# A change to a kernel

A Trainium2 kernel in raw Bass. Each change is traced through the code before it is run; then its result is given, and at the end why.

## The inputs

From the reference program:

~~~python
kernel_name = 'mk_audio_tower_d1_tok_audfeat1024_r4_3d906a'
~~~

The reference program's inputs, by name, type and shape:

~~~text
x: float32 [32, 750, 256]
L0_tok_W1: float32 [256, 256, 12]
L0_tok_b1: float32 [256]
L0_tok_W2: float32 [256, 256, 12]
L0_tok_b2: float32 [256]
L0_tok_gamma: float32 [256]
L0_tok_beta: float32 [256]
L0_tok_adpfactor: float32 []
L0_attn_Wq: float32 [256, 256]
L0_attn_bq: float32 [256]
L0_attn_Wk: float32 [256, 256]
L0_attn_bk: float32 [256]
L0_attn_Wv: float32 [256, 256]
L0_attn_bv: float32 [256]
L0_attn_Wo: float32 [256, 256]
L0_attn_bo: float32 [256]
L0_attn_m: float32 [16]
L0_ffn_w_gate: float32 [768, 256]
L0_ffn_w_up: float32 [768, 256]
L0_ffn_w_down: float32 [256, 768]
~~~

## The kernel

This version passes the check below. Parts that the changes do not touch are left out, as marked.

~~~python
import math
from collections import namedtuple
from contextlib import ExitStack
import concourse.bass as bass
from concourse import mybir
F32, F32R = mybir.dt.float32, mybir.dt.float32r
I16, U16, I32 = mybir.dt.int16, mybir.dt.uint16, mybir.dt.int32
ACT = mybir.ActivationFunctionType
ALU = mybir.AluOpType
RMAX = bass.bass_isa.ReduceOp.max
AXX, XY = mybir.AxisListType.X, mybir.AxisListType.XY
PASSES = ((0, 0), (0, 1), (1, 0))
B, L, D, KC = 32, 750, 256, 12
PAD = (KC - 2) // 2
N = (L + 2 * PAD - KC) // 2 + 1
CH = D // 128
J = KC // 2
TAPS = 3
GRP = J // TAPS
NW = 2 * CH * GRP
NF = 5
SL = N // 3 + 1
XL = 3 * SL + 2
OFF = (PAD + 1) // 2, PAD // 2
T, TOK = 3, N // 3
# ... lines 26 to 28 left out
POS = 1, 2, 0, 3, 4
# ... lines 30 to 34 left out
NTOK = B * N
# ... lines 36 to 39 left out
def wait(eng, sem, count):
    if not isinstance(count, int) or count > 0:
        eng.wait_ge(sem, count)
H_RING = 6
EVEN = TOK // 16 * 16
def token_rows(eng, dst, src, sem):
    eng.dma_start(dst[0:EVEN], src[0:EVEN]).then_inc(sem, 16)
    eng.dma_start(dst[EVEN:TOK], src[EVEN:TOK]).then_inc(sem, 16)
# ... lines 48 to 50 left out
    def cut(self, name, shape, dt=F32):
        tile = self.nc.alloc_sbuf_tensor_at(name, shape, dt, offset=self.at)
        size = math.prod(shape[1:]) * (2 if dt == I16 else 4)
        self.at += (size + 31) // 32 * 32
        return tile[:]
# ... lines 56 to 59 left out
class AttentionPrep:
    def __init__(self, nc, ctx, a, dram, cuts, hole):
        def sem(name):
            return ctx.enter_context(nc.semaphore(name))
# ... lines 64 to 76 left out
        self.xn3T = hole.cut("xn3T", [128, 2, CH, N])
# ... lines 78 to 81 left out
    def load_weights(self, sp):
        sp.sem_inc(self.arena_free, 1)
        for i, name in enumerate(("WqT", "WkT", "WvT")):
            sp.dma_start(self.qkv_w_raw[:, :, i * D:(i + 1) * D], self.a[name]).then_inc(self.qkv_in, 16)
    def load(self, sp):
        sp.dma_start(self.m_rep, self.a["m_rep"]).then_inc(self.consts_in, 16)
        sp.dma_start(self.wo, self.a["WoT"]).then_inc(self.consts_in, 16)
        for i, name in enumerate(("bq", "bk", "bv")):
# ... lines 90 to 93 left out
    def scalar(self, act):
        act.wait_ge(self.qkv_in, 16 * 3)
        act.activation(self.qkv_w[0], self.qkv_w_raw, ACT.Copy).then_inc(self.qkv_w_hi, 1)
# ... lines 97 to 99 left out
    def vector(self, dve):
        dve.wait_ge(self.qkv_w_hi, 1)
        dve.tensor_tensor(self.qkv_w[1], self.qkv_w_raw, self.qkv_w[0].bitcast(F32), ALU.subtract).then_inc(self.qkv_w_lo, 1)
    def gpsimd(self, pool):
        pool.wait_ge(self.arena_free, 1)
        for tile, value in ((self.ident, 0.0), (self.block_ones, 1.0), (self.neg_half, -0.5), (self.eps, LN_EPS),
                            (self.n_base, float(N))):
# ... lines 107 to 125 left out
class WeightQuantiser:
    def __init__(self, nc, ctx, a, cuts):
        def sem(name):
            return ctx.enter_context(nc.semaphore(name))
# ... lines 130 to 138 left out
    def load(self, sp):
        for i, (name, _r, _i) in enumerate(self.mats):
# ... lines 141 to 173 left out
def conv_tower(nc, ctx, a, dram, arena, work, bank, rstd_all, shift_all):
    used = []
    def sem(name):
        used.append(ctx.enter_context(nc.semaphore(name)))
        return used[-1]
# ... lines 179 to 181 left out
    x_raw = work.cut("x_raw", [128, 2, 2, XL])
    stream = work.cut("stream", [128, 2, NF, SL])
    s_part = [work.cut(f"s_part{p}", [128, 2, 2, NF, SL], F32R) for p in range(2)]
    bias12 = work.cut("bias12", [128, 2 * D])
    g_raw = Arena(nc, work.at)
    gamma_beta = work.cut("gamma_beta", [128, 2, D])
    gamma, beta = gamma_beta[:, 0], gamma_beta[:, 1]
    y_raw = Arena(nc, work.at)
    y = work.cut("y", [128, T, 2 * D])[0:TOK]
    z, gate = y[:, :, 0:D], y[:, :, D:2 * D]
    h_raw = Arena(nc, work.at)
    h = work.cut("h", [128, 2, T, D])[0:TOK]
    small, at = work.cut("small", [128, 64]), [0]
# ... lines 195 to 202 left out
    w_bufs = [at.cut(f"w_raw{i}", [128, TAPS, 2 * D]) for i, at in enumerate((*raw_at, h_raw))]
# ... lines 204 to 211 left out
        sem(x) for x in ("w_ends_ready", "w_signs", "w_twos", "w_hi", "w_lo", "eyes_set"))
    zeros_set, x_in = sem("zeros_set"), [sem(f"x_in{i}") for i in range(2)]
    diff_ready, stream_ready, mix_ready, s_hi, s_lo = (
        sem(x) for x in ("diff_ready", "stream_ready", "mix_ready", "s_hi", "s_lo"))
# ... lines 216 to 237 left out
    def sync(sp):
        def load_w(w):
# ... lines 240 to 243 left out
            for k, name in enumerate(("W1T", "W2T")):
                sp.dma_start(w_raw[w][:, :, k * D:(k + 1) * D], a[name][:, w]).then_inc(w_in[i], 16)
        def load_x(k):
            b, c = divmod(k, CH)
            wait(sp, stream_ready, k - 1)
            for ph in range(2):
                sp.dma_start(x_raw[:, k % 2, ph, OFF[ph]:OFF[ph] + N], a["xT"][:, b, c, ph]).then_inc(x_in[k % 2], 16)
# ... lines 251 to 259 left out
        for i, name in enumerate(("gamma", "beta")):
# ... lines 261 to 275 left out
    def scalar(act):
        for dst, src in ((bias12[:, 0:D], a["b1"]), (bias12[:, D:2 * D], a["b2"]), (adp, a["adp"])):
            act.dma_start(dst, src.rearrange("(o n) -> o n", o=1).broadcast_to([dst.shape[0], src.shape[0]])
                          ).then_inc(consts_in, 16)
        def high(k):
# ... lines 281 to 286 left out
            act.activation(s_part[0][:, k % 2], stream[:], ACT.Copy).then_inc(s_hi, 1)
        for w in range(NW):
# ... lines 289 to 292 left out
            act.activation(conv_w[0][:, w, 0::NF - 1], ends(raw), ACT.Copy).then_inc(w_hi, 1)
            act.wait_ge(w_signs, 2 * w + 2)
            act.activation(conv_w[0][:, w, 1:3], w_sum, ACT.Copy).then_inc(w_hi, 1)
            act.wait_ge(w_twos, w + 1)
            act.activation(conv_w[0][:, w, 3], two_bank(w)[:], ACT.Copy).then_inc(w_hi, 1)
# ... lines 298 to 315 left out
    def gpsimd(pool):
# ... lines 317 to 324 left out
        def streams(k):
            pool.wait_ge(x_in[k % 2], 32 * (k // 2 + 1))
            wait(pool, s_lo, k)
            for f, p, q, op in ((3, 3, 1, ALU.subtract), (1, 1, 2, ALU.add), (2, 1, 2, ALU.subtract),
                                (0, 2, 0, ALU.subtract), (4, 4, 2, ALU.subtract)):
# ... lines 330 to 333 left out
            pool.tensor_tensor(stream[:, :, 1], stream[:, :, 3], stream[:, :, 1], ALU.subtract).then_inc(stream_ready, 1)
# ... lines 335 to 384 left out
    def scale_rows(dve, n):
        dve.wait_ge(mv_ready[0], T * (n + 1))
        for t in range(T):
            dve.scalar_tensor_tensor(z[:, t], z[:, t], mv[0][:, t, 0:1], gamma[0:TOK], ALU.subtract, ALU.mult
# ... lines 389 to 401 left out
    def vector(dve):
        dve.memset(x_raw[:], 0.0).then_inc(zeros_set, 1)
        def mix(k):
            dve.wait_ge(diff_ready, k + 1)
            t = stream[:, :, 3]
            dve.scalar_tensor_tensor(stream[:, :, 0], t, 0.5, stream[:, :, 0], ALU.mult, ALU.subtract)
            dve.scalar_tensor_tensor(stream[:, :, 2], stream[:, :, 2], 3.0, t, ALU.mult, ALU.add)
            dve.scalar_tensor_tensor(stream[:, :, 4], t, -2.0, stream[:, :, 4], ALU.mult, ALU.add).then_inc(mix_ready, 1)
        def low(k):
            dve.wait_ge(s_hi, k + 1)
            dve.tensor_tensor(s_part[1][:, k % 2], stream[:], s_part[0][:, k % 2].bitcast(F32), ALU.subtract
                              ).then_inc(s_lo, 1)
        for w in range(NW):
# ... lines 415 to 421 left out
            dve.tensor_tensor(w_minus, w_ends, raw[:, 1], ALU.subtract).then_inc(w_signs, 1)
            dve.wait_ge(w_hi, 3 * w + 1)
            dve.tensor_tensor(conv_w[1][:, w, 0::NF - 1], ends(raw), conv_w[0][:, w, 0::NF - 1].bitcast(F32), ALU.subtract
# ... lines 425 to 427 left out
            dve.tensor_tensor(conv_w[1][:, w, 1:3], w_sum, conv_w[0][:, w, 1:3].bitcast(F32), ALU.subtract
                              ).then_inc(w_lo, 1)
            dve.wait_ge(w_hi, 3 * w + 3)
            dve.tensor_tensor(conv_w[1][:, w, 3], two_bank(w)[:], conv_w[0][:, w, 3].bitcast(F32), ALU.subtract
# ... lines 432 to 454 left out
    def tensor(pe):
        def product(s, c, w, i, first, last):
            ph, grp = w // GRP % 2, w % GRP
            for j, (a_, b_) in enumerate(PASSES):
                mm = pe.matmul(conv_bank(s, i)[0:TOK], s_part[a_][:, c, ph, POS[i], grp:grp + TOK],
                               conv_w[b_][:, w, POS[i]], start=(first and j == 0), stop=(last and j == 2))
            return mm
        def twice(w):
            if w < NW:
                pe.wait_ge(w_in[RAW_OF[w]], 32 * (RAW_OF[:w].count(RAW_OF[w]) + 1))
                wait(pe, w_lo, 3 * (w - (8 - NF) + 1))
                for k in range(TAPS):
                    mm = pe.matmul(two_bank(w)[:], eyes[:, k], w_raw[w][:, k], start=(k == 0), stop=(k == TAPS - 1))
                mm.then_inc(w_twos, 1)
        pe.wait_ge(eyes_set, TAPS)
        for w in range(2):
            twice(w)
        for s in range(B):
            for c in range(CH):
                ws = range(2 * GRP * c, 2 * GRP * (c + 1))
                pe.wait_ge(s_lo, CH * s + c + 1)
                if s == 0:
                    for w in ws:
                        pe.wait_ge(w_lo, 3 * (w + 1))
                        for i in range(NF):
                            mm = product(s, c, w, i, w == 0, w == NW - 1)
                            if w == NW - 1:
                                mm.then_inc(comp_done, 1)
                        twice(w + 2)
                    if c == 0:
                        mm.then_inc(first_done, 1)
                    continue
                for i in range(NF):
                    use = NF * s + i - 8
                    if c == 0 and use >= 0:
                        pe.wait_ge(out_sum, SUMS * (use // NF) + FREED[use % NF])
                    for w in ws:
                        mm = product(s, c, w, i, w == 0, w == NW - 1)
                    if c == 1:
                        mm.then_inc(comp_done, 1)
                if c == 0:
                    mm.then_inc(first_done, 1)
    def finished(eng, n):
        eng.wait_ge(out_sum, SUMS * n)
    def dead_weights(eng, halves):
        if halves == 1:
            eng.wait_ge(first_done, B)
        else:
            eng.wait_ge(comp_done, NF * B)
    def stored(eng, n):
        eng.wait_ge(h_stored[n % 2], 32 * (n // 2 + 1))
    def normed(eng, n):
        eng.wait_ge(shift_ready, n + 1)
    return ConvPrograms(sync, last_store, scalar, sigmoid_gate, sigmoid_z, gpsimd, inv_std, vector, take_last, shift, gate_norm,
                        scale_rows, silu_norm, tensor, finished, dead_weights, stored, normed, [s.num for s in used])
def attention(nc, ctx, dram, x_max, prep, quant, conv, near, work, bank, weights, x_rows, x_in, rstd_all, shift_all):
    used = []
    def sem(name):
        used.append(ctx.enter_context(nc.semaphore(name)))
        return used[-1]
    NH3 = T * 2 * HEADS
    qkv_w, wo, bias_qkv, ident, head_mask = prep.qkv_w, prep.wo, prep.bias_qkv, prep.ident, prep.head_mask
    neg_half, eps, h, h_in, bias_o, qk, v, qk_sq, xn3T = (
        prep.neg_half, prep.eps, prep.h, prep.h_in, prep.bias_o, prep.qk, prep.v, prep.qk_sq, prep.xn3T)
    def row_tile(name, shape):
        return work.cut(name, shape)[0:TOK]
# ... lines 521 to 529 stand in the diff
    neg_mean = row_tile("neg_mean", [128, T])
    var_eps, rstd, shift = row_tile("a_var_eps", [128, T]), row_tile("a_rstd", [128, 2, T]), row_tile("a_shift", [128, 2, T])
    x_amax, x_amax1 = work.cut("x_amax", [128, B]), work.cut("x_amax1", [128, 1])
    XNT, QT = bank[0:2], bank[0:2]
    QK = bank[2], bank[4], bank[5]
    V01, V2, MWO, HEADM = bank[3], bank[6], bank[7], bank[5]
    XN3T = bank[2], bank[4]
    ATT = bank[3], bank[6]
    xn_ready, h_bo_ready = sem("xn_ready"), sem("h_bo_ready")
    all_reduced = sem("all_reduced")
    xnT_done, xnT_hi, xnT_lo = sem("xnT_done"), sem("xnT_hi"), sem("xnT_lo")
# ... lines 541 to 548 stand in the diff
    xn3T_done, xn3T_ready, x_amax_ready = sem("xn3T_done"), sem("xn3T_ready"), sem("x_amax_ready")
    h2_stored, xn3T_stored = [sem(f"h2_stored{i}") for i in range(2)], [sem(f"xn3T_stored{i}") for i in range(2)]
    def steps(run, last=4):
        for s in range(B + last):
            run(s, s % 2, lambda k, s=s: 0 <= s - k < B)
    def stored(par, count):
        return 8 * (count - par)
    def moved(par, count):
        return 16 * (count - par)
    block = ctx.enter_context(nc.Block())
    @block.sync
    def _(sp):
        conv.sync(sp)
        conv.dead_weights(sp, 1)
        prep.load_weights(sp)
        for n in range(3):
            conv.stored(sp, n)
            token_rows(sp, h[:, n], dram["h"][n], h_in[n])
        prep.load(sp)
        conv.dead_weights(sp, 2)
        quant.load(sp)
        conv.last_store(sp)
        def load_h(n):
            conv.stored(sp, n)
            token_rows(sp, h[:, n % H_RING], dram["h"][n], h_in[n % H_RING])
        def run(s, par, has):
            n = s + 2
            if 3 <= n < B:
                wait(sp, h2_ready, 2 * (n - H_RING + 1))
                load_h(n)
            if s == B + 2:
                sp.wait_ge(headm_done, B)
                for i in range(2):
                    sp.wait_ge(xn3T_stored[i], 16 * ROWS_RING)
                for n in range(ROWS_RING):
                    sp.dma_start(x_rows[:, n], dram["xn3T"][:, :, n * FT:(n + 1) * FT]).then_inc(x_in[n], 16)
            if has(4):
                m = s - 4
                sp.wait_ge(h2_ready, 2 * m + 2)
                token_rows(sp, dram["h2"][m:m + 1].rearrange("b p t d -> p (b t) d"), h2[:, par], h2_stored[par])
            if has(5):
                m, mp = s - 5, 1 - par
                sp.wait_ge(xn3T_ready, 2 * m + 2)
                sp.dma_start(dram["xn3T"][:, :, m * N:(m + 1) * N], xn3T[:, mp]).then_inc(xn3T_stored[mp], 16)
        steps(run, 5)
        for par in range(2):
            sp.wait_ge(h2_stored[par], 16 * B)
            sp.wait_ge(xn3T_stored[par], 8 * B)
    @block.scalar
    def _(act):
        conv.scalar(act)
        prep.scalar(act)
        def normalise(n):
            act.wait_ge(h_in[n % H_RING], 32 * (n // H_RING + 1))
            conv.normed(act, n)
            wait(act, xnT_done, 2 * (n - 1))
            for t in range(T):
                act.activation(xn[:, n % 2, t], h[:, n % H_RING, t], ACT.Identity, scale=rstd_all[:, n, t:t + 1],
                               bias=shift_all[:, n, t:t + 1]).then_inc(xn_ready, 1)
# ... lines 608 to 619 stand in the diff
                for c in range(CH):
                    act.wait_ge(xnT_done, 2 * s + c + 1)
                    act.activation(xnT[0][par][:, c], XNT[c][:, 0:N], ACT.Copy).then_inc(xnT_hi, 1)
            if s == 0:
                conv.sigmoid_z(act, B - 1)
            if 0 < s < 3:
                normalise(s + 1)
            if s > B and has(3):
                combined(s - 3)
            if s == B + 2:
                weights.scalar(act, 0)
            if has(4):
                m = s - 4
                act.wait_ge(shift_ready, m + 1)
                wait(act, xn3T_done, 2 * (m - 1))
                for t in range(T):
                    act.activation(xn3[:, par, t], h2[:, par, t], ACT.Identity, scale=rstd[:, par, t:t + 1],
                                   bias=shift[:, par, t:t + 1]).then_inc(xn3_ready, 1)
            if has(1):
                n, np_ = s - 1, 1 - par
                wait(act, norm2_ready, 4 * n)
                for t in range(T):
                    act.wait_ge(qk_ready, 3 * n + t + 1)
                    act.activation(qk_sq[:, t], qk[:, np_, t], ACT.Square).then_inc(sq_ready, 1)
            if s == B + 2:
                weights.scalar(act, 1)
            if s <= B and has(3):
                combined(s - 3)
            if s > B and has(2):
                queries(s - 2, par)
            if has(4):
                m = s - 4
                wait(act, xn3T_stored[par], stored(par, m))
                wait(act, x_amax_ready, m - 1)
                for c in range(CH):
                    act.wait_ge(xn3T_done, 2 * m + c + 1)
                    act.activation(xn3T[:, par, c], XN3T[c][:, 0:N], ACT.Copy).then_inc(xn3T_ready, 1)
            if has(1):
                n = s - 1
                act.wait_ge(norm2_ready, 4 * n + 4)
                act.activation(nr[:], norm2[:], ACT.Sqrt).then_inc(root_ready, 1)
            if s <= B and has(2):
                queries(s - 2, par)
            if 3 <= s and s + 1 < B:
                normalise(s + 1)
        for n in range(2):
            normalise(n)
        prep.exponents(act)
        conv.sigmoid_gate(act, B - 1)
        steps(run)
    @block.gpsimd
    def _(pool):
        conv.gpsimd(pool)
        prep.gpsimd(pool)
        pool.wait_ge(prep.consts_in, 16 * 6)
        def run(s, par, has):
            if has(0):
                pool.wait_ge(xn_ready, T * s + T)
                rows = h[:, s % H_RING]
                pool.tensor_tensor(rows, rows, bias_o[0:TOK, None, :].broadcast_to([TOK, T, D]), ALU.add
                                   ).then_inc(h_bo_ready, 1)
            if s == 0:
                conv.inv_std(pool, 0, B - 1)
            if has(1):
                n, np_ = s - 1, 1 - par
                pool.wait_ge(inv_ready, n + 1)
                rows = qk[:, np_].rearrange("p t (h e) -> p (t h) e", e=HD)
                pool.tensor_tensor(rows, rows, inv_norm[:, np_, :, None].broadcast_to([TOK, NH3, HD]), ALU.mult
# ... lines 688 to 693 stand in the diff
                wait(pool, shift_ready, m)
                pool.tensor_tensor(var_eps[:], mv[:, :, 1], eps[0:TOK], ALU.add).then_inc(veps_ready, 1)
                pool.tensor_scalar(neg_mean[:], mv[:, :, 0], -1.0, None, ALU.mult).then_inc(veps_ready, 1)
                pool.wait_ge(veps_ready, 2 * m + 2)
                wait(pool, xn3_ready, 3 * (m - 1))
                pool.tensor_tensor(rstd[:, mp], var_eps[:], neg_half[0:TOK], ALU.pow).then_inc(rstd_ready, 1)
                pool.wait_ge(rstd_ready, m + 1)
                pool.tensor_tensor(shift[:, mp], neg_mean[:], rstd[:, mp], ALU.mult).then_inc(shift_ready, 1)
        def run_and_quantise(s, par, has):
            run(s, par, has)
            if 4 <= s < 10:
                quant.gpsimd(pool, s - 4)
        steps(run_and_quantise)
        pool.wait_ge(x_amax_ready, B + 1)
        pool.partition_all_reduce(x_max[:], x_amax1[:], 128, RMAX).then_inc(all_reduced, 1)
        pool.wait_ge(all_reduced, 1)
    @block.vector
    def _(dve):
        conv.vector(dve)
        prep.vector(dve)
# ... lines 714 to 719 stand in the diff
            dve.wait_ge(h_bo_ready, m + 1)
            dve.wait_ge(att_done, 2 * m + 2)
            dve.tensor_tensor(h2[:, mp, 0:2], ATT[0][0:TOK].rearrange("p (t d) -> p t d", t=2),
                              h[:, m % H_RING, 0:2], ALU.add).then_inc(h2_ready, 1)
            dve.tensor_tensor(h2[:, mp, 2], ATT[1][0:TOK, 0:D], h[:, m % H_RING, 2], ALU.add).then_inc(h2_ready, 1)
            dve.wait_ge(h2_ready, 2 * m + 2)
            for t in range(T):
                dve.bn_stats(stats[:, t], h2[:, mp, t]).then_inc(stats_ready, 1)
            dve.wait_ge(stats_ready, 3 * m + 3)
            wait(dve, shift_ready, m)
            for t in range(T):
                dve.bn_aggr(mv[:, t], stats[:, t]).then_inc(mv_ready, 1)
        def run(s, par, has):
            if has(0):
                for c in range(CH):
                    dve.wait_ge(xnT_hi, 2 * s + c + 1)
# ... lines 736 to 743 stand in the diff
            if s == 0:
                conv.shift(dve, B - 2)
                conv.gate_norm(dve, B - 1)
                conv.scale_rows(dve, B - 1)
            if s == 2:
                conv.shift(dve, B - 1)
            if has(1):
                n, np_ = s - 1, 1 - par
                wait(dve, headm_done, n - 1)
                for t in range(T):
                    dve.wait_ge(qk_done, 3 * n + t + 1)
                    dve.tensor_tensor(qk[:, np_, t], QK[t][0:TOK], bias_qkv[0:TOK, 0:2 * D], ALU.add
                                      ).then_inc(qk_ready, 1)
                dve.wait_ge(v_done, 3 * n + 2)
                dve.tensor_tensor(v[:, np_, 0:2], V01[0:TOK].rearrange("p (t d) -> p t d", t=2),
                                  bias_qkv[0:TOK, None, 2 * D:3 * D].broadcast_to([TOK, 2, D]), ALU.add
                                  ).then_inc(v_ready, 1)
                wait(dve, inv_ready, n)
                for t in range(T):
                    half = slice(t * 2 * HEADS, (t + 1) * 2 * HEADS)
                    dve.wait_ge(sq_ready, 3 * n + t + 1)
                    dve.tensor_reduce(norm2[:, half], qk_sq[:, t].rearrange("p (h e) -> p h e", e=HD), AXX, ALU.add
                                      ).then_inc(norm2_ready, 1)
                dve.wait_ge(norm2_ready, 4 * n + 3)
                dve.tensor_scalar(norm2[:], norm2[:], 1e-24, None, ALU.max).then_inc(norm2_ready, 1)
# ... lines 769 to 774 stand in the diff
                dve.wait_ge(headm_done, n + 1)
                dve.tensor_tensor(head_m[:, par].rearrange("p c q -> p (c q)"), HEADM[:, 0:D],
                                  head_mask[:].rearrange("p c q -> p (c q)"), ALU.mult).then_inc(headm_ready, 1)
            if has(1):
                n, np_ = s - 1, 1 - par
                inv = inv_norm[:, np_]
                dve.wait_ge(root_ready, n + 1)
                dve.reciprocal(inv, nr[:]).then_inc(newton, 1)
                dve.wait_ge(newton, 3 * n + 1)
                dve.tensor_tensor(nr[:], inv, inv, ALU.mult).then_inc(newton, 1)
                dve.wait_ge(newton, 3 * n + 2)
                dve.scalar_tensor_tensor(nr[:], nr[:], -0.5, norm2[:], ALU.mult, ALU.mult).then_inc(newton, 1)
                dve.wait_ge(newton, 3 * n + 3)
                dve.scalar_tensor_tensor(inv, nr[:], 1.5, inv, ALU.add, ALU.mult).then_inc(inv_ready, 1)
            if s == 1:
                conv.silu_norm(dve, B - 1)
            if has(4):
                m = s - 4
                dve.wait_ge(xn3T_ready, 2 * m + 2)
                dve.tensor_reduce(x_amax[:, m:m + 1], xn3T[:, par].rearrange("p c n -> p (c n)"), AXX, ALU.max,
                                  apply_absolute_value=True).then_inc(x_amax_ready, 1)
            if s <= B and has(3):
                residual(s - 3, 1 - par)
        def run_and_quantise(s, par, has):
            run(s, par, has)
            if 4 <= s < 10:
                quant.vector(dve, s - 4)
        steps(run_and_quantise)
        dve.wait_ge(x_amax_ready, B)
        dve.tensor_reduce(x_amax1[:], x_amax[:], AXX, ALU.max).then_inc(x_amax_ready, 1)
    @block.tensor
    def _(pe):
        conv.tensor(pe)
        conv.finished(pe, B - 1)
        pe.wait_ge(prep.built, 3)
        pe.wait_ge(prep.consts_in, 16 * 6)
        def transposes(dst, src, done):
            for c in range(CH):
                for t in range(T):
                    tr = pe.transpose(dst[c][:, t * TOK:(t + 1) * TOK], src[:, t, c * 128:(c + 1) * 128],
                                      ident[0:TOK, 0:TOK])
                tr.then_inc(done, 1)
        def qkv(n, par):
            pe.wait_ge(xnT_lo, 2 * n + 2)
            wait(pe, xn3T_ready, 2 * (n - 3))
            wait(pe, headm_ready, n - 1)
            def product(dst, t, lo, hi, done):
                for c in range(CH):
                    for i, (a_, b_) in enumerate(PASSES):
                        mm = pe.matmul(dst, xnT[a_][par][:, c, t * TOK:(t + 1) * TOK], qkv_w[b_][:, c, lo:hi],
                                       start=(c == 0 and i == 0), stop=(c == CH - 1 and i == 2))
                mm.then_inc(done, 1)
            for t in range(T):
                product(QK[t][0:TOK], t, 0, 2 * D, qk_done)
            wait(pe, h2_ready, 2 * (n - 2))
# ... lines 830 to 837 stand in the diff
                pe.wait_ge(h2_ready, 2 * m)
# ... lines 839 to 846 stand in the diff
            pe.wait_ge(xn3_ready, 3 * m + 3)
            if s <= B:
                pe.wait_ge(qk_ready, 3 * (s - 1) + 2)
            transposes(XN3T, xn3[:, par], xn3T_done)
# ... lines 851 to 857 stand in the diff
            if has(1):
                if s == 1:
                    conv.finished(pe, B)
                    pe.wait_ge(prep.qkv_w_lo, 1)
                if not has(4):
                    wait(pe, qk_ready, 3 * (s - 1))
                    wait(pe, v_ready, 2 * (s - 1))
                qkv(s - 1, 1 - par)
# ... lines 866 to 879 stand in the diff
                weights.tensor(pe, 1)
            if s != B + 1 and has(4):
                turn_rows(s, s - 4, par)
            if has(2):
# ... lines 884 to 890 stand in the diff
                transposes(QT, qk[:, par], qT_done)
                pe.wait_ge(v_ready, 2 * n + 2)
                if has(1):
                    pe.wait_ge(qk_ready, 3 * (s - 1) + 3)
                for c in range(CH):
                    f = slice(c * 128, (c + 1) * 128)
                    for t in range(T):
                        mm = pe.matmul(HEADM[:, f], v[:, par, t, f], qk[:, par, t, D + c * 128:D + (c + 1) * 128],
                                       start=(t == 0), stop=(t == T - 1))
                mm.then_inc(headm_done, 1)
            if s <= B and has(3):
                product(s, s - 3, 1 - par)
            if s == B + 1:
                turn_rows(s, s - 4, par)
        steps(run)
    return [x.num for x in used]
class Chain:
    def __init__(self, eng, sem):
        self.eng, self.sem, self.n = eng, sem, 0
    def step(self, ins):
        self.n += 1
        ins.then_inc(self.sem, 1)
        self.eng.wait_ge(self.sem, self.n)
def ffn_weights(nc, ctx, quant, ident, gu_w, down_w, bank):
    groups = []
    for i in range(2):
        for k in range(CH):
            for r in range(0, HT, 3):
                groups.append((i, [(r + j, k) for j in range(3)],
                               lambda p, i=i, k=k, r=r: gu_w[p][:, k, i * NI + r * 128:i * NI + (r + 3) * 128]))
    for k in range(0, HT, 2):
        groups.append((2, [(r, k + j) for j in range(2) for r in range(CH)],
                       lambda p, k=k: down_w[p][:, k:k + 2].rearrange("q k d -> q (k d)")))
    span = range(4), range(4, len(groups))
    w_turned, w_hi, w_lo = (ctx.enter_context(nc.semaphore(x)) for x in ("w_turned", "ffn_w_hi", "ffn_w_lo"))
    def part(i):
        return [(g, *groups[g]) for g in span[i]] if 0 <= i < 2 else []
    def tensor(pe, i):
        for g, mat, tiles, _put in part(i):
            wait(pe, w_lo, g - len(bank) + 1)
            for n, (r, k) in enumerate(tiles):
                tr = pe.transpose(bank[g % len(bank)][:, n * 128:(n + 1) * 128], quant.raw[mat][:, r, k * 128:(k + 1) * 128],
                                  ident)
            tr.then_inc(w_turned, 1)
    def scalar(act, i):
        for g, _mat, tiles, put in part(i):
            act.wait_ge(w_turned, g + 1)
            act.activation(put(0), bank[g % len(bank)][:, 0:128 * len(tiles)], ACT.Copy).then_inc(w_hi, 1)
    def vector(dve, i):
        for g, _mat, tiles, put in part(i):
            dve.wait_ge(w_hi, g + 1)
            dve.tensor_tensor(put(1), bank[g % len(bank)][:, 0:128 * len(tiles)], put(0).bitcast(F32), ALU.subtract
# ... lines 943 to 955 left out
NB = 8
UNITS = 3 * NFT
KEPT = NFT - G_RING
class FfnBuffers:
    ROWS_AT = 2 * SLOTS * CH * FT * 4 + 2 * 2 * HT * FT * 2 + 12288
    def __init__(self, nc, ctx, cuts_x, x_rows):
# ... lines 962 to 969 left out
        rows_at = cuts_x.at + 12288
# ... lines 971 to 974 left out
        assert rows_at == at0 + self.ROWS_AT
# ... lines 976 to 982 left out
def ffn_products(nc, dram, gu_w, x_int, x_max, sx, buf, x_in, s_3, s_u, o_top, o_far, o_in):
    with ExitStack() as ctx:
        def sb(name, shape, dt=F32):
            return ctx.enter_context(nc.sbuf_tensor(name, shape, dt))
        def sem(name):
            return ctx.enter_context(nc.semaphore(name))
# ... lines 989 to 1078 left out
        def _(act):
            def quantise(n):
                if n < NFT:
                    act.wait_ge(x_in[n % ROWS_RING], 16 * (n // ROWS_RING + 1))
                    act.activation(x_int[:, :, tokens(n)], x_rows[:, n % ROWS_RING], ACT.Copy, scale=inv_x[:, 0:1]
                                   ).then_inc(int_ready, 1)
            def split(m):
                if m < UNITS:
# ... lines 1087 to 1089 left out
                    if m in LOW_BY_VECTOR:
                        act.activation(x_part[0][:, m % SLOTS], x_int[:, :, tokens(m % NFT)], ACT.Copy).then_inc(part_hi, 2)
                        return
                    act.activation(x_part[0][:, m % SLOTS], x_int[:, :, tokens(m % NFT)], ACT.Copy).then_inc(part_hi, 1)
                    wait(act, part_ready, m)
                    act.activation(x_full, x_int[:, :, tokens(m % NFT)], ACT.Copy).then_inc(part_hi, 1)
            def take_gate(n):
                wait(act, top_seen, n - G_RING + 1)
                wait(act, g_stored[n % G_RING], 16 * (n // G_RING))
                for i in range(HT // 2):
                    act.wait_ge(done, HT * n + 2 * i + 2)
                    act.activation(g[:, n % G_RING, 2 * i:2 * i + 2], banks(n, i), ACT.Copy).then_inc(g_taken, 2)
            def gate_chain(n):
                act.wait_ge(g_in[n % G_RING], 16 * (n // G_RING + 1))
                wait(act, gs_ready, n - 1)
                act.activation(gi[:, n % 2], g[:, n % G_RING], ACT.Copy, scale=f_g[:, 0:1]).then_inc(gi_ready, 1)
                act.wait_ge(gi_ready, n + 1)
                act.activation(g[:, n % G_RING], gi[:, n % 2], ACT.Sigmoid, scale=s_g[:, 0:1]).then_inc(sig_ready, 1)
            def take_up(n):
                wait(act, o_ready, n - 1)
                for i in range(HT // 2):
                    act.wait_ge(done, HT * (2 * NFT + n) + 2 * i + 2)
                    act.activation(ui[:, n % 2, 2 * i:2 * i + 2], banks(2 * NFT + n, i), ACT.Copy, scale=f_u[:, 0:1]
                                   ).then_inc(ui_taken, 2)
            def search_tile(n):
                wait(act, se_p_ready, n)
                for mt in range(HT):
                    act.wait_ge(se_done, HT * n + mt + 1)
                    act.activation(gi[:, 0, mt], pair[mt // 2][:, mt % 2, 0:FT], ACT.Copy, scale=f_g[:, 0:1]
# ... lines 1119 to 1133 left out
            act.activation(gi_top[:], g_pos[:], ACT.Copy, scale=f_g[:, 0:1]).then_inc(gi_top_ready, 1)
# ... lines 1135 to 1151 left out
        def _(pool):
            def split(m):
# ... lines 1154 to 1158 left out
                pool.tensor_tensor(x_part[1][:, m % SLOTS], x_full, x_part[0][:, m % SLOTS].bitcast(F32), ALU.subtract
# ... lines 1160 to 1162 left out
            for i, (dst, src) in enumerate(((g_pos, g_row), (g_neg, g_neg_row))):
                pool.wait_ge(row_ready, i + 1)
                pool.partition_all_reduce(dst[:], src[:], 128, RMAX).then_inc(all_max, 1)
# ... lines 1166 to 1179 left out
        def _(dve):
            def split_low(m):
# ... lines 1182 to 1184 left out
                dve.tensor_tensor(x_part[1][:, m % SLOTS], x_int[:, :, tokens(m % NFT)], x_part[0][:, m % SLOTS].bitcast(F32),
                                  ALU.subtract).then_inc(part_ready, 1)
# ... lines 1187 to 1201 left out
            def search_tile(n):
# ... lines 1203 to 1205 left out
                dve.tensor_tensor(se_part[1], x_int[:, :, bass.ds(n * FT, FT)], se_part[0].bitcast(F32), ALU.subtract
# ... lines 1207 to 1291 left out
        def _(pe):
            def product(dst, w0, parts, ready):
                for c in range(CH):
                    for i, (a_, b_) in enumerate(PASSES):
                        mm = pe.matmul(dst, gu_w[a_][:, c, w0:w0 + 128], parts[b_][:, c],
                                       start=(c == 0 and i == 0), stop=(c == CH - 1 and i == 2))
                mm.then_inc(ready, 1)
# ... lines 1299 to 1327 left out
def ffn_down(nc, dram, down_w, buf, o_far, o_in, o_top, s_3, s_u, oi, o_part, out):
# ... lines 1329 to 1333 left out
    BATCHES = [*range(KEPT * FT // N, B), *range(KEPT * FT // N)]
    with ExitStack() as ctx:
        def sb(name, shape, dt=F32):
            return ctx.enter_context(nc.sbuf_tensor(name, shape, dt))
        def sem(name):
            return ctx.enter_context(nc.semaphore(name))
        h2, res = buf.h2_rows[0:TOK], buf.res[0:TOK]
        tmp, s_4, f_4 = sb("o_tmp", [128, 1]), sb("s_4", [128, 1]), sb("f_4", [128, 1])
        bank = [ctx.enter_context(nc.psum_tensor(f"down_bank{i}", [128, 512], F32)) for i in range(NB)]
# ... lines 1343 to 1380 left out
        def _(act):
            act.wait_ge(scales, 4)
            def quantise(j):
                if j < NH:
# ... lines 1385 to 1388 left out
                    act.activation(oi[:, j % OI_RING], o_tile(i)[:, :, j % 2 * HALF:(j % 2 + 1) * HALF], ACT.Copy,
# ... lines 1390 to 1392 left out
            for j in range(NH):
                quantise(j + AHEAD)
                for k in (2 * j, 2 * j + 1):
# ... lines 1396 to 1398 left out
                        wait(act, stored[i % RES_RING], 32 * (i // RES_RING))
                    act.activation(res[:, i % RES_RING, t], bank[k % NB][0:TOK, 0:D], ACT.Copy, scale=s_4[0:TOK, 0:1]
                                   ).then_inc(ffn_ready, 1)
        @block.vector
        def _(dve):
            chain = Chain(dve, scales)
            chain.step(dve.tensor_scalar(tmp[:], o_top[:], s_3[:, 0:1], s_u[:, 0:1], ALU.mult, ALU.mult))
            chain.step(dve.tensor_scalar(s_4[:], tmp[:], 1.0 / QMAX, 1e-12, ALU.mult, ALU.max))
            chain.step(dve.reciprocal(tmp[:], s_4[:]))
            chain.step(dve.tensor_scalar(f_4[:], tmp[:], s_3[:, 0:1], s_u[:, 0:1], ALU.mult, ALU.mult))
            for j in range(NH):
                dve.wait_ge(oi_ready, j + 1)
                wait(dve, down_done, 2 * (j - 1))
                dve.tensor_copy(o_part[0][:, j % 2], oi[:, j % OI_RING]).then_inc(hi_ready, 1)
                dve.wait_ge(hi_ready, j + 1)
                dve.tensor_tensor(o_part[1][:, j % 2], oi[:, j % OI_RING], o_part[0][:, j % 2].bitcast(F32), ALU.subtract
                                  ).then_inc(lo_ready, 1)
        @block.tensor
        def _(pe):
            for j in range(NH):
                pe.wait_ge(lo_ready, j + 1)
                for e in range(2):
                    k = 2 * j + e
                    wait(pe, ffn_ready, k - NB + 1)
                    for c in range(HT):
                        for i, (a_, b_) in enumerate(PASSES):
                            mm = pe.matmul(bank[k % NB][0:TOK, 0:D], o_part[a_][:, j % 2, c, e * TOK:(e + 1) * TOK],
                                           down_w[b_][:, c], start=(c == 0 and i == 0), stop=(c == HT - 1 and i == 2))
                    mm.then_inc(down_done, 1)
def build(nc, a, out):
    with ExitStack() as ctx:
        def scalar(name):
            return ctx.enter_context(nc.sbuf_tensor(name, [128, 1], F32))
        x_max, sx, s_u, s_3, o_top = (scalar(x) for x in ("x_max", "sx", "s_u", "s_3", "o_top"))
        dram = {"h": nc.dram_tensor("h_dram", (B, TOK, T, D), F32, kind="Internal").ap(),
                "h2": nc.dram_tensor("h2_dram", (B, TOK, T, D), F32, kind="Internal").ap(),
                "xn3T": nc.dram_tensor("xn3T_dram", (128, CH, NTOK), F32, kind="Internal").ap(),
                "g": nc.dram_tensor("g_dram", (NFT, 128, HT, FT), F32, kind="Internal").ap(),
                "gs": nc.dram_tensor("gs_dram", (NFT, 128, HT, FT), I16, kind="Internal").ap(),
                "o": nc.dram_tensor("o_dram", (KEPT, 128, HT, FT), F32, kind="Internal").ap()}
        rstd_all, shift_all = (ctx.enter_context(nc.sbuf_tensor(x, [TOK, B, T], F32)) for x in ("rstd_all", "shift_all"))
        arena, cuts, cuts_x, cuts_o, cuts_d = arenas(nc, ctx, "arena", 2 * NW * NF * 2 * D * 4, 5)
        gu_w = [cuts.cut(f"gu_w{p}", [128, CH, 2 * NI], F32R) for p in range(2)]
        down_w = [cuts.cut(f"down_w{p}", [128, HT, D], F32R) for p in range(2)]
        cuts_x.at = cuts_o.at = cuts.at
        x_int = cuts_x.cut("x_int", [128, CH, NTOK], I16)
        cuts_d.at = cuts_x.at
        quant = WeightQuantiser(nc, ctx, a, cuts)
        hole = Arena(nc, cuts.at)
        cuts.at = max(cuts.at, cuts_x.at)
# ... lines 1449 to 1454 stand in the diff
            bank = [tower.enter_context(nc.psum_tensor(f"bank{i}", [128, 512], F32)) for i in range(8)]
            conv_work, att_work = arenas(nc, tower, "work", WORK, 2)
            near = Arena(nc, arena.at)
            conv = conv_tower(nc, tower, a, dram, arena, conv_work, bank, rstd_all, shift_all)
            weights = ffn_weights(nc, tower, quant, prep.ident, gu_w, down_w, [bank[i] for i in (0, 1, 5)])
            past = conv.sems + attention(nc, tower, dram, x_max, prep, quant, conv, near, att_work, bank, weights, x_rows, x_in,
                                          rstd_all, shift_all)
        clear_past(nc, past)
        buf = FfnBuffers(nc, ctx, cuts_x, x_rows)
        o_far = cuts_o.cut("o_far", [128, FAR, HT, FT])
        ffn_products(nc, dram, gu_w, x_int, x_max, sx, buf, x_in, s_3, s_u, o_top, o_far, o_in)
        o_part = [cuts_d.cut(f"o_part{p}", [128, 2, HT, 2 * TOK], F32R) for p in range(2)]
        oi = buf.gi.rearrange("q b m t -> q (b m t)").rearrange("q (b m t) -> q b m t", b=4, m=HT)
        ffn_down(nc, dram, down_w, buf, o_far, o_in, o_top, s_3, s_u, oi, o_part, out)
def kernel(x, L0_tok_W1, L0_tok_b1, L0_tok_W2, L0_tok_b2, L0_tok_gamma, L0_tok_beta, L0_tok_adpfactor,
           L0_attn_Wq, L0_attn_bq, L0_attn_Wk, L0_attn_bk, L0_attn_Wv, L0_attn_bv, L0_attn_Wo, L0_attn_bo,
           L0_attn_m, L0_ffn_w_gate, L0_ffn_w_up, L0_ffn_w_down):
    import numpy as np
    import concourse.bacc as bacc
    from concourse.bass_utils import run_bass_kernel_spmd
    def conv_rows(w):
        w = np.asarray(w).reshape(D, CH, 128, GRP, TAPS, 2)
        return np.ascontiguousarray(w.transpose(2, 1, 5, 3, 4, 0).reshape(128, NW, TAPS, D))
    def chunk_rows(w):
        return np.ascontiguousarray(np.asarray(w).reshape(CH, 128, D).transpose(1, 0, 2))
    xT = np.ascontiguousarray(np.asarray(x).reshape(B, N, 2, CH, 128)[:, :, ::-1].transpose(4, 0, 3, 2, 1))
    arrays = {
        "xT": xT, "W1T": conv_rows(L0_tok_W1), "W2T": conv_rows(L0_tok_W2),
        "b1": L0_tok_b1, "b2": L0_tok_b2, "gamma": L0_tok_gamma, "beta": L0_tok_beta,
        "adp": np.asarray(L0_tok_adpfactor).reshape(1),
        "WqT": chunk_rows(L0_attn_Wq), "WkT": chunk_rows(L0_attn_Wk), "WvT": chunk_rows(L0_attn_Wv),
        "WoT": chunk_rows(L0_attn_Wo), "bq": L0_attn_bq, "bk": L0_attn_bk, "bv": L0_attn_bv, "bo": L0_attn_bo,
        "m_rep": np.ascontiguousarray(np.repeat(np.asarray(L0_attn_m), HD).reshape(CH, 128).T),
        "w_gate": L0_ffn_w_gate, "w_up": L0_ffn_w_up, "w_down": L0_ffn_w_down,
    }
    arrays = {k: np.ascontiguousarray(v) for k, v in arrays.items()}
    nc = bacc.Bacc("TRN2", target_bir_lowering=False, num_devices=1)
    a = {k: nc.dram_tensor(f"in_{k}", v.shape, mybir.dt.from_np(v.dtype), kind="ExternalInput").ap()
         for k, v in arrays.items()}
    out = nc.dram_tensor("out", (NTOK, D), F32, kind="ExternalOutput").ap()
    build(nc, a, out)
    r = run_bass_kernel_spmd(nc, [{f"in_{k}": v for k, v in arrays.items()}], core_ids=[0])
    return r.results[0]["out"].reshape(B, N, D)
~~~

## The check

Each version is built for the chip and then run in the instruction-level simulator with its race detector on. The run must end, and the outputs must be finite and agree with the reference within bounds. A version can fail by a data race, a semaphore race, a deadlock, NaN or inf, wrong values, a read of memory that it has not written, or a refusal by the build. The simulator fills memory that was never written with NaN and refuses most reads of bytes that still belong to an earlier tile. The race detector takes semaphore waits and drains, with what follows from them, as order. Queue order serves between TensorE's matmuls and transposes, except in the row-tile case below; on another engine it does not order a compute instruction's write after an earlier compute instruction's read, whatever the distance. It also counts as data races, when nothing orders them, two engines on one PSUM bank and 32-partition quadrant, reads included; two matmuls from different row tiles of one tiling mode into one bank and quadrant; and two Pool instructions in which different Q7 cores both read or both write the same 16 partitions, the cores being counted from each operand's start partition. A wait on an engine's compute instruction covers its earlier compute instructions. Most reads of SBUF or PSUM bytes last written under another tensor's name are refused, padding included.

## Change 1, to the kernel above

~~~diff
--- before.py
+++ after.py
@@ -521,9 +521,10 @@
     xn = near.cut("xn", [128, 2, T, D])[0:TOK]
     xnT = [[near.cut(f"xnT{p}_{i}", [128, CH, N], F32R) for i in range(2)] for p in range(2)]
     norm2, inv_norm, nr = row_tile("norm2", [128, NH3]), row_tile("inv_norm", [128, 2, NH3]), row_tile("nr", [128, NH3])
-    qT = work.cut("qT", [128, 2, CH, N])
+    qT = [work.cut(f"qT{p}", [128, 2, CH, N], F32R) for p in range(2)]
+    qT_full = near.cut("qT_full", [128, CH, N])
     head_m = work.cut("head_m", [128, 2, CH, 128])
-    m_wo = work.cut("m_wo", [128, CH, D])
+    m_wo = [work.cut("m_wo0", [128, CH, D], F32R), prep.m_wo_low]
     h2 = row_tile("h2", [128, 2, T, D])
     xn3 = row_tile("xn3", [128, 2, T, D])
     stats, mv = row_tile("a_stats", [128, T, 6]), row_tile("a_mv", [128, T, 2])
@@ -541,8 +542,8 @@
     qk_done, v_done, qk_ready, v_ready = sem("qk_done"), sem("v_done"), sem("qk_ready"), sem("v_ready")
     sq_ready, norm2_ready, newton, inv_ready, root_ready = sem("sq_ready"), sem("norm2_ready"), sem("newton"), sem("inv_ready"), sem("root_ready")
     qkn_ready, qT_done, qT_ready = sem("qkn_ready"), sem("qT_done"), sem("qT_ready")
-    headm_done, headm_ready, mwo_done, mwo_ready = (
-        sem(x) for x in ("headm_done", "headm_ready", "mwo_done", "mwo_ready"))
+    headm_done, headm_ready, mwo_done, mwo_ready, mwo_low, qT_low = (
+        sem(x) for x in ("headm_done", "headm_ready", "mwo_done", "mwo_ready", "mwo_low", "qT_low"))
     att_done, h2_ready, stats_ready, mv_ready = (sem(x) for x in ("att_done", "h2_ready", "a_stats_ready", "a_mv_ready"))
     veps_ready, rstd_ready, shift_ready, xn3_ready = (
         sem(x) for x in ("a_veps_ready", "a_rstd_ready", "shift_ready", "xn3_ready"))
@@ -608,12 +609,14 @@
         def combined(m):
             act.wait_ge(mwo_done, m + 1)
             wait(act, att_done, 2 * m)
-            act.activation(m_wo[:].rearrange("p c d -> p (c d)"), MWO[:], ACT.Copy).then_inc(mwo_ready, 1)
+            act.activation(m_wo[0].rearrange("p c d -> p (c d)"), MWO[:], ACT.Copy).then_inc(mwo_ready, 1)
         def queries(n, par):
             wait(act, att_done, 2 * (n - 1))
             for c in range(CH):
                 act.wait_ge(qT_done, 2 * n + c + 1)
-                act.activation(qT[:, par, c], QT[c][:, 0:N], ACT.Copy).then_inc(qT_ready, 1)
+                act.activation(qT[0][:, par, c], QT[c][:, 0:N], ACT.Copy).then_inc(qT_ready, 1)
+                wait(act, qT_low, n)
+                act.activation(qT_full[:, c], QT[c][:, 0:N], ACT.Copy).then_inc(qT_ready, 1)
         def run(s, par, has):
             if has(0):
                 wait(act, v_done, 3 * (s - 1))
@@ -688,6 +691,11 @@
                                    ).then_inc(qkn_ready, 1)
             if s == 1:
                 conv.inv_std(pool, 1, B - 1)
+            if has(2):
+                n = s - 2
+                pool.wait_ge(qT_ready, 4 * n + 4)
+                wait(pool, att_done, 2 * (n - 1))
+                pool.tensor_tensor(qT[1][:, par], qT_full, qT[0][:, par].bitcast(F32), ALU.subtract).then_inc(qT_low, 1)
             if has(3):
                 m, mp = s - 3, 1 - par
                 pool.wait_ge(mv_ready, 3 * m + 3)
@@ -714,6 +722,11 @@
         conv.take_last(dve, B - 1)
         dve.wait_ge(prep.consts_in, 16 * 6)
         dve.wait_ge(prep.m_steps, 3 + CH)
+        def combined_low(m):
+            dve.wait_ge(mwo_ready, m + 1)
+            wait(dve, att_done, 2 * m)
+            dve.tensor_tensor(m_wo[1].rearrange("p c d -> p (c d)"), MWO[:],
+                              m_wo[0].rearrange("p c d -> p (c d)").bitcast(F32), ALU.subtract).then_inc(mwo_low, 1)
         def residual(m, mp):
             wait(dve, h2_stored[mp], moved(mp, m))
             wait(dve, xn3_ready, 3 * (m - 1))
@@ -736,8 +749,10 @@
                     dve.tensor_tensor(xnT[1][par][:, c], XNT[c][:, 0:N], xnT[0][par][:, c].bitcast(F32),
                                       ALU.subtract).then_inc(xnT_lo, 1)
             if s == B + 2:
+                dve.wait_ge(qT_low, B)
                 weights.vector(dve, 0)
             if s > B and has(3):
+                combined_low(s - 3)
                 residual(s - 3, 1 - par)
             if s == B + 2:
                 weights.vector(dve, 1)
@@ -769,6 +784,8 @@
                 dve.wait_ge(v_done, 3 * n + 3)
                 dve.tensor_tensor(v[:, np_, 2], V2[0:TOK, 0:D], bias_qkv[0:TOK, 2 * D:3 * D], ALU.add
                                   ).then_inc(v_ready, 1)
+            if s <= B and has(3):
+                combined_low(s - 3)
             if has(2):
                 n = s - 2
                 wait(dve, mwo_done, n - 1)
@@ -830,8 +847,8 @@
             for t in range(T):
                 product(V2[0:TOK, 0:D] if t == 2 else V01[0:TOK, t * D:(t + 1) * D], t, 2 * D, 3 * D, v_done)
         def product(s, m, mp):
-            pe.wait_ge(mwo_ready, m + 1)
-            pe.wait_ge(qT_ready, 2 * m + 2)
+            pe.wait_ge(mwo_low, m + 1)
+            pe.wait_ge(qT_low, m + 1)
             if s <= B:
                 pe.wait_ge(v_ready, 2 * (s - 1) + 2)
             else:
@@ -839,8 +856,9 @@
             for t in range(T):
                 dst = ATT[1][0:TOK, 0:D] if t == 2 else ATT[0][0:TOK, t * D:(t + 1) * D]
                 for c in range(CH):
-                    mm = pe.matmul(dst, qT[:, mp, c, t * TOK:(t + 1) * TOK], m_wo[:, c],
-                                   start=(c == 0), stop=(c == CH - 1))
+                    for i, (a_, b_) in enumerate(PASSES):
+                        mm = pe.matmul(dst, qT[a_][:, mp, c, t * TOK:(t + 1) * TOK], m_wo[b_][:, c],
+                                       start=(c == 0 and i == 0), stop=(c == CH - 1 and i == 2))
                 if t:
                     mm.then_inc(att_done, 1)
         def turn_rows(s, m, par):
@@ -851,7 +869,7 @@
         def run(s, par, has):
             if has(0):
                 pe.wait_ge(xn_ready, T * s + T)
-                wait(pe, qT_ready, 2 * (s - 2))
+                wait(pe, qT_ready, 4 * (s - 2))
                 if not has(3):
                     wait(pe, xnT_lo, 2 * s)
                 transposes(XNT, xn[:, par], xnT_done)
@@ -866,14 +884,14 @@
             if has(3):
                 m, mp = s - 3, 1 - par
                 pe.wait_ge(headm_ready, m + 1)
-                wait(pe, mwo_ready, m)
+                wait(pe, mwo_low, m)
                 for c in range(CH):
                     mm = pe.matmul(MWO[:, c * D:(c + 1) * D], head_m[:, mp, c], wo[:, c], start=True, stop=True)
                 mm.then_inc(mwo_done, 1)
             if s == B + 1:
                 product(s, s - 3, 1 - par)
             if s == B + 2:
-                pe.wait_ge(qT_ready, 2 * B)
+                pe.wait_ge(qT_ready, 4 * B)
                 pe.wait_ge(headm_ready, B)
                 weights.tensor(pe, 0)
                 product(s, s - 3, 1 - par)
@@ -884,7 +902,7 @@
                 n = s - 2
                 pe.wait_ge(qkn_ready, n + 1)
                 if s > B:
-                    pe.wait_ge(qT_ready, 2 * n)
+                    pe.wait_ge(qT_ready, 4 * n)
                     pe.wait_ge(headm_ready, n)
                 if has(0):
                     pe.wait_ge(xnT_lo, 2 * s + 2)
@@ -1449,6 +1467,7 @@
         prep = AttentionPrep(nc, ctx, a, dram, cuts, hole)
         rows_at = Arena(nc, cuts_x.at + FfnBuffers.ROWS_AT)
         x_rows = rows_at.cut("x_rows", [128, ROWS_RING, CH, FT])
+        prep.m_wo_low = rows_at.cut("m_wo1", [128, CH, D], F32R)
         x_in = [ctx.enter_context(nc.semaphore(f"rows_in{i}")) for i in range(ROWS_RING)]
         o_in = [ctx.enter_context(nc.semaphore(f"o_in{i}")) for i in range(O_SLOTS)]
         with ExitStack() as tower:
~~~

### Trace

1. Hunks in order.
   - `qT` becomes two F32R tensors in `work`, and `qT_full` is cut from `near`.
   - `m_wo[0]` stays in `work`; `m_wo[1]` is `prep.m_wo_low`.
   - Semaphores `mwo_low` and `qT_low` are new.
   - ACT `combined` writes `m_wo[0]`. `queries` writes `qT[0]` and `qT_full`, four `qT_ready` counts a batch.
   - Pool gains the `qT[1]` subtraction.
   - DVE gains `combined_low`, called in two places, and `wait_ge(qT_low, B)`.
   - PE `product` waits on the low semaphores and runs three passes. `qT_ready` thresholds double, and the MWO wait becomes `mwo_low`.
   - `m_wo1` is cut after `x_rows`.

2. `qT_ready` counts. For batch n, c=0 and c=1 give 2 each, so batch n ends at 4n+4. PE at step s waits `4 * (s - 2)`. At s=3 this is 4 (batch 0), and at s=31 it is 116 (batch 28). The previous QT batch is s-3, which ends at 4(s-2), so both ACT reads of banks 0 and 1 are over. For s=33, n=31, the wait is 124, covering batch 30. At s=34, `4 * B` = 128 covers batch 31 before `weights.tensor(pe, 0)` takes banks 0 and 1.

3. Is s=32 covered? There `has(0)` is false and `s > B` is false, so no direct `qT_ready` wait precedes the QT transposes of batch 30. `turn_rows(32, 28, par)` comes first and does `pe.wait_ge(xn3_ready, 3 * m + 3)`. That is raised in ACT step 32, behind `queries(29)` of step 31. A wait on an engine's compute instruction covers its earlier compute instructions, including the added copy. No overwrite there.

4. `qT_full` has a single buffer. ACT writes it after `wait(act, qT_low, n)`, meaning Pool has read batch n-1. Pool reads after `qT_ready` 4n+4. First trip: n=0, no wait, two copies, Pool waits 4. Last trip: n=31 waits 31, then Pool waits 128. Both halves are written under that name before the read.

5. `qT[0]` and `qT[1]`, slot n%2: the last reader is product(n-2), whose `att_done` reaches 2(n-1). ACT and Pool both wait for that. Pool's read of `qT[0]` for n-2 precedes `qT_low` n-1, which product(n-2) waited for. The two Pool inputs and the output are SBUF, start at partition 0, and have shape [128, 2, 375], so GpSimd touches no PSUM.

6. `m_wo`: ACT batch m waits `mwo_done` m+1 and `att_done` 2m. DVE waits `mwo_ready` m+1, reads MWO and `m_wo[0]`, and writes `m_wo[1]`. PE's next MWO write waits `mwo_low` m, so bank 7 is never shared by two engines at once. Overwriting `m_wo[0]` needs product(m-1), which needed `mwo_low` m, so DVE's read is finished. DVE has only one PSUM input, as the vector engine requires.

7. Could the new waits close a cycle? Middle trip s=10.
   - DVE's qk, norm and v work precedes `combined_low(7)`, which waits for ACT `combined(7)`.
   - ACT reaches that after `xn3` of batch 6 (Pool shift in step 9) and the squares (`qk_ready`, earlier in DVE step 10).
   - PE's MWO(7) needs `headm_ready` 8, from DVE step 9, and `mwo_low` 7, also step 9.
   - Pool's low(8) needs queries(8), hence `qkn_ready` 9 from Pool step 9, then PE QT(8).
   - PE product(7) needs `qT_low` 8, from Pool step 9.
   - Pool's shift(7) then follows DVE residual(7).

   Every dependence points to an earlier step or an earlier place, so there is no cycle.

8. Tail. At s=33 PE runs MWO(30), then product(30), which needs `qT_low` 31 (Pool step 32) and `mwo_low` 31 (DVE at once in step 33). QT(31) comes afterwards, and Pool low(31) takes 128. At s=34 DVE waits `qT_low` 32, already raised in Pool step 33, then does `weights.vector(dve, 0)`, then `combined_low(31)`. PE's weights group 3 needs `w_lo` 1. ACT has done `combined(31)` first and then `weights.scalar(act, 0)`. PE then waits `mwo_low` 32. This finishes.

9. Does `qT_full` share bytes with the weights? `near` starts at `arena.at` before `conv_tower` cuts from it, apparently the arena base. xn takes 6144 bytes and four xnT take 3008 each, so `qT_full` is 18176 to 21184. If NI is 768 (the constant is left out), `gu_w0` is 0 to 12288 and `gu_w1` 12288 to 24576. Then ACT's `put(0)` misses `qT_full`, while DVE's `put(1)` hits it. `dve.wait_ge(qT_low, B)` stands before exactly that write, closing it. The old conv weights there were read by PE before the first QT transpose, so ACT's first write is ordered through `qT_done`.

10. `work` overlay. Does the growth reach conv data still used in steps 0 to 2? Conv offsets: x_raw 6080, stream to 11136, s_parts to 31296, then bias12, gamma, y, h, small. Attention with HEADS 16 (left out): norms 1536, two qT 6016 each to 13568, head_m to 15616, m_wo0 to 17664, h2 and xn3 to 29952, small tiles about 416, to 30368. That stays under 31296, so y and h used by `conv.silu_norm(dve, B - 1)` are untouched. The conv parts beneath were consumed before the first `qT_done`; Pool's write is behind it too.

11. `m_wo1` is 2048 bytes right after `x_rows`, so the SP prefetch at s=34, which fills only `x_rows`, cannot hit it. Might it overlap prep tensors such as `qk_sq` or `h`, which are live in steps 3 to 34? The prep cuts, SLOTS, FT and ROWS_RING are left out. An estimate puts the prep end near 154000 and `m_wo1` near or above it, below the arena size of 163840. This cannot be settled from the printed lines. No printed writer reaches those bytes.

12. Numerics and operands. The three PASSES (hi·hi, hi·lo, lo·hi) match the qkv form. Start is at c=0,i=0 and stop at c=1,i=2. Interleaved t=0 and t=1 groups in one bank are sequential and complete, with disjoint columns. The stationary slice of 125 columns matches the shape used for xnT. `m_wo[0].rearrange` acts on an AP, since `cut` returns `tile[:]`. Both new semaphores go through `sem`, so they are in `used` and cleared later.

13. Weighing. No counter, bank or buffer fault is found. The riskiest access is DVE's write of `gu_w[1]` over `qT_full`, closed by `dve.wait_ge(qT_low, B)`. The leftover risk is the unseen placement of `m_wo1`, which would show as a data race or a foreign-tile read. The forecast is a pass.

Verdict before the run: it passes the check (chance of passing: 82 in 100).

### Result

The version passed the check. It also gave the right result on a Trainium2 chip.

## Why change 1 passed

A near version failed with a data race:

~~~text
RaceCondition: Single-core race (core 0)
WRITE(gu_w1_50) without proper synchronization with prior op READ(qT_full_115) which is Pool instruction #756, but this WRITE is only synchronized with Pool instructions through #755.
Prior Instruction I-3968 :  PL TensorTensor wait:S[att_done]>=60 out=[dt.float32r@qT1_114_set+750:[[1500, 128], [1, 750]]] in=[dt.float32@qT_full_115_set:[[750, 128], [1, 750]], dt.float32@qT0_113_set+750:[[1500, 128], [1, 750]]] op=AluOpType.subtract  update:S[qT_low]++1
[cut]
~~~

From that version to this one:

~~~diff
--- before.py
+++ after.py
@@ -750,4 +750,5 @@
                                       ALU.subtract).then_inc(xnT_lo, 1)
             if s == B + 2:
+                dve.wait_ge(qT_low, B)
                 weights.vector(dve, 0)
             if s > B and has(3):
~~~

The tightest spot is the tail. `qT_full` is cut from `near`, over bytes that `gu_w[1]` takes later; the near version's message shows this overlap. Pool is the last reader of `qT_full`, in the subtraction that raises `qT_low`.

At s = B + 2 the chain into `weights.vector(dve, 0)` runs through `w_turned` and `ffn_w_hi`. PE issues `weights.tensor(pe, 0)` after `pe.wait_ge(qT_ready, 4 * B)`, which proves only that ACT has written `qT_full`. The PE wait that covers Pool's last read, `pe.wait_ge(qT_low, m + 1)` with m = 31, comes afterwards in `product`. So `dve.wait_ge(qT_low, B)` alone orders the write: the 32nd increment is batch 31's.

The near version differs only by that line. Its message names WRITE(gu_w1_50) against Pool #756 reading `qT_full`. That instruction waits `att_done` >= 60 = 2 * (31 - 1), so it is batch 31. Coverage stopped at #755, likely the batch 29 shift seen through `shift_ready` 30.

The deciding rule is the check's: the race detector takes semaphore waits and what follows from them as order. The skill's overview supports it, since engines run in parallel and synchronize only through semaphores.

The trace in hindsight. Steps 9 and 13 decided it: they picked DVE's write of `gu_w[1]` over `qT_full` and the line that closes it, the pair the near version raced on. Step 8 placed PE's `mwo_low` wait after the first weight groups.

The sums in steps 9 and 10 recount: 18176 to 21184, 31296 and 30368.

Step 9 rests on NI = 768 and on where `near` starts; step 10 rests on HEADS = 16. The message confirms the overlap itself.

Step 11's "near 154000" is a guess. Its "No printed writer reaches those bytes" is unsupported: `conv_w` is written in printed lines, but its placement is left out. The passing run settles the placement doubt for the checker, and the correct chip result agrees.

To carry over. When a change adds a scratch buffer in reused SBUF, find its last reader on every engine and check that the next owner's write is ordered after that read, by a wait on that reader's own semaphore, a drain or what follows from them, not just by a wait for the semaphore of whoever filled the buffer.
